# A change to a kernel

A Trainium2 kernel in Tile for eight cores. Each change is traced through the code before it is run; then its result is given, and at the end why.

## The inputs

From the reference program:

~~~python
kernel_name = 'mk_macaron_d2_jaxref_r8_523bbe'
~~~

The reference program's inputs, by name, type and shape, before any split over the cores:

~~~text
L0_attn_x: bfloat16 [2, 1024, 256]
L0_attn_w_qkv: bfloat16 [768, 256]
L0_attn_w_proj: bfloat16 [256, 256]
L0_ffn_w_fc: bfloat16 [640, 256]
L0_ffn_w_proj: bfloat16 [256, 640]
L1_attn_wq: bfloat16 [256, 256]
L1_attn_wk: bfloat16 [256, 64]
L1_attn_wv: bfloat16 [256, 64]
L1_attn_wo: bfloat16 [256, 256]
L1_ffn_w1: bfloat16 [1024, 256]
L1_ffn_b1: bfloat16 [1024]
L1_ffn_w2: bfloat16 [256, 1024]
L1_ffn_b2: bfloat16 [256]
~~~

## The kernel

This version passes the check below.

~~~python
import concourse.bass as bass
from concourse import mybir
F32 = mybir.dt.float32
BF = mybir.dt.bfloat16
I32 = mybir.dt.int32
ALU = mybir.AluOpType
ACT = mybir.ActivationFunctionType
AX = mybir.AxisListType
def input_shard_spec():
    return {}
def kernel(tc, ins, outs):
    nc = tc.nc
    out = outs[0]
    with (
        tc.sbuf_pool(name="const", bufs=1) as cpool,
        tc.sbuf_pool(name="work", bufs=2) as wpool,
    ):
        Kernel(tc, nc, ins, out, cpool, wpool).run()
def steps(gens, order):
    for k in order.split():
        next(gens[k], None)
class Kernel:
    def __init__(self, tc, nc, ins, out, cpool, wpool):
        self.tc, self.nc, self.ins, self.out = tc, nc, ins, out
        self.c, self.w = cpool, wpool
    def ct(self, shape, dt, name):
        return self.c.tile(shape, dt, name=name)
    def wt(self, shape, dt, name, bufs=2):
        return self.w.tile(shape, dt, name=name, tag=name, bufs=bufs)
    def big(self, shape, dt=F32):
        return self.pp.tile(shape, dt, name="big", tag="big", bufs=2)
    def s1(self, shape, dt=F32):
        return self.pp.tile(shape, dt, name="s1", tag="s1", bufs=4)
    def st(self, shape, dt=F32):
        return self.pp.tile(shape, dt, name="st", tag="st", bufs=self.stb)
    def pv(self, shape, dt=F32):
        return self.pp.tile(shape, dt, name="pv", tag="pv", bufs=1)
    def misc(self, shape, dt=F32):
        return self.st(shape, dt)
    def run(self):
        self.loads()
        x4 = {}
        with self.tc.psum_pool(name="psum", bufs=1) as self.pp:
            self.stb, self.two = 3, True
            self.front(x4)
        for t in range(2):
            self.exchange(t)
        with self.tc.psum_pool(name="psum1", bufs=1) as self.pp:
            self.stb, self.two = 3, False
            with self.tc.manual_schedule(engines={mybir.EngineType.PE, mybir.EngineType.DVE, mybir.EngineType.Activation}):
                self.attn1(x4)
    def front(self, x4):
        nc = self.nc
        E = mybir.EngineType
        xa, xb = {}, {}
        yT = self.ct([128, 2, 16, 2, 8], BF, "yT")
        with self.tc.manual_schedule(engines={E.PE, E.DVE, E.Activation, E.Pool}):
            g = {
                "x": self.ffn0(self.x2[0], xb, 0, True), "y": self.ffn0(self.x2[1], xb, 1, True),
                "p": self.prep_ffn1(),
            }
            self.startup(xa, g)
            g.update({"a": self.attn0(0, xa, yT), "b": self.attn0(1, xa, yT), "d": self.dummies()})
            steps(g, "a b a b a b a b a b x y a b a b x y p a b a b x y a b a b a b a b p a b a b a b x y d a b x y p")
            nc.scalar.activation(out=self.warm[:], in_=self.last_e, func=ACT.Gelu)
            g.update({"m": self.mid(0, yT, xb, x4), "n": self.mid(1, yT, xb, x4)})
            steps(g, "m n m n m n m n m n m n p m n p m n m n m n m n p p p p m n m n m m n n m n m n m n m n d m n m n m n m n")
            for k in g.values():
                for _ in k:
                    pass
            nc.scalar.activation(out=self.warm[:], in_=self.last_r, func=ACT.Exp)
    def mid(self, t, yT, xb, x4):
        x2 = yield from self.l0_proj(t, yT, xb)
        r = {}
        yield from self.ffn0(x2, r, 0)
        x = yield from self.ffn1(r[0], f"x4_{t}")
        x4[t] = x
        self.x4done.append(t)
        yield from self.kv_send(t, x)
    def dummies(self):
        while len(self.x4done) < 2:
            src = self.wqkvT
            ps = self.pv([128, 512])
            for _ in range(6):
                self.nc.tensor.matmul(ps[:], lhsT=self.ident[:], rhs=src[:, 0, 0:512], start=True, stop=True)
            yield 0
    def startup(self, xa, g):
        nc = self.nc
        self.x4done = []
        self.consts_a()
        s1 = self.abs_sum(self.wfc, "fc", False)
        s2 = self.abs_sum(self.wpr, "pr", False)
        self.consts_b()
        self.alloc_l1()
        self.wfcT = self.ct([128, 2, 640], BF, "wfcT")
        self.wprT = self.ct([128, 5, 256], BF, "wprT")
        self.wqkvT = self.ct([128, 2, 768], BF, "wqkvT")
        self.wqrep = self.ct([128, 2, 16, 8, 16], BF, "wqrep")
        f = [self.ffn0(self.x1[t], xa, t) for t in range(2)]
        am1, thr1 = self.thresholds(s1, 640 * 256, 1e-5, 0.7, "fc")
        am2, thr2 = self.thresholds(s2, 640 * 256, 1e-5, 0.7, "pr")
        self.ternary(self.wfc[:].rearrange("p a b -> p (a b)"), thr1)
        for kt in range(2):
            self.transpose_kt(self.wfc, self.wfcT, [kt], self.st([128, 1, 640], BF))
        steps({"f": f[0], "h": f[1]}, "f h f h f h")
        tern_pr = self.ternary_steps(self.wpr[:].rearrange("p a b -> p (a b)"), thr2)
        next(tern_pr)
        steps(g, "p p")
        next(f[0])
        next(f[1])
        for _ in tern_pr:
            pass
        self.c0 = self.ct([128, 1], F32, "c0")
        nc.vector.tensor_scalar(out=self.c0[:], in0=am1[:], scalar1=am1[:, 0:1], scalar2=0.5, op0=ALU.mult, op1=ALU.mult)
        nc.vector.tensor_scalar(out=self.c0[:], in0=self.c0[:], scalar1=am2[:, 0:1], scalar2=None, op0=ALU.mult)
        next(f[0])
        self.transpose_kt(self.wpr, self.wprT, [0, 1, 2], self.st([128, 3, 256], BF))
        self.transpose_kt(self.wpr, self.wprT, [3, 4], self.pv([128, 2, 256], BF))
        steps(g, "p p")
        next(f[1])
        steps(g, "x y x y x y")
        next(f[0])
        for kt in range(2):
            self.transpose_kt(self.wqkv, self.wqkvT, [kt], self.st([128, 1, 768], BF))
        next(f[1])
        next(f[0])
        next(f[1])
        for kt in range(2):
            nc.vector.tensor_copy(
                out=self.wqrep[:, kt],
                in_=self.wqkvT[:, kt, 0:256].rearrange("p (i d) -> p i d", d=16).unsqueeze(2).broadcast_to([128, 16, 8, 16]),
            )
        next(f[0])
        next(f[1])
        steps(g, "p p p p")
    def loads(self):
        nc = self.nc
        ins = {k: (a[:, :, :] if len(a.shape) == 3 else a[:, :] if len(a.shape) == 2 else a[:]) for k, a in self.ins.items()}
        x = ins["L0_attn_x"]
        def load(eng, name, key, shape, n=None):
            t = self.ct(shape, BF, name)
            src = ins[key] if n is None else ins[key].rearrange("(n p) d -> p n d", p=128)
            eng.dma_start(out=t[:], in_=src)
            return t
        sy, sc, g = nc.sync, nc.scalar, nc.gpsimd
        self.wfc = load(sy, "wfc", "L0_ffn_w_fc", [128, 5, 256], 5)
        self.wpr = load(sc, "wpr", "L0_ffn_w_proj", [128, 2, 640], 2)
        self.warm = self.ct([128, 1], F32, "warm")
        nc.vector.memset(self.warm[:], 0.0)
        nc.scalar.activation(out=self.warm[:], in_=self.warm[:], func=ACT.Exp)
        pid = sy.partition_id()
        b, cc = pid // 4, pid % 4
        xf = x.flatten_outer_dims()
        x1 = self.ct([128, 2, 256], BF, "x1")
        sy.dma_start(out=x1[:], in_=xf[bass.ds(pid * 256, 256), :].rearrange("(t p) d -> p t d", p=128))
        self.wqkv = load(sy, "wqkv", "L0_attn_w_qkv", [128, 6, 256], 6)
        xv = x.rearrange("b (i c t) d -> b c i t d", c=4, t=16)
        x2 = self.ct([128, 2, 256], BF, "x2")
        for t in range(2):
            src = xv[bass.ds(b, 1), bass.ds(cc, 1), t * 8 : (t + 1) * 8]
            sy.dma_start(out=x2[:, t, :], in_=src[0, 0])
        self.x1 = [x1[:, t, :] for t in range(2)]
        self.x2 = [x2[:, t, :] for t in range(2)]
        self.w1 = load(sy, "w1", "L1_ffn_w1", [128, 8, 256], 8)
        self.w2 = load(sy, "w2", "L1_ffn_w2", [128, 2, 1024], 2)
        self.wp0 = load(sy, "wp0", "L0_attn_w_proj", [128, 2, 256], 2)
        self.b1 = self.ct([128, 1024], BF, "b1")
        self.b2 = self.ct([128, 256], BF, "b2")
        nc.vector.memset(self.b1[:], 0.0)
        nc.vector.memset(self.b2[:], 0.0)
        sy.dma_start(out=self.b1[0:1, :], in_=ins["L1_ffn_b1"].unsqueeze(0))
        sy.dma_start(out=self.b2[0:1, :], in_=ins["L1_ffn_b2"].unsqueeze(0))
        self.wq = load(sy, "wq", "L1_attn_wq", [128, 2, 256], 2)
        self.wk = load(sy, "wk", "L1_attn_wk", [128, 2, 64], 2)
        self.wv = load(sy, "wv", "L1_attn_wv", [128, 2, 64], 2)
        self.wo = self.ct([64, 4, 256], BF, "wo")
        wov = ins["L1_attn_wo"].rearrange("(j h d) e -> h j d e", h=4, d=8)
        for h in range(4):
            sy.dma_start(out=self.wo[:, h, :], in_=wov[h])
    def iota(self, name, shape, pat, base=0, cm=0, dt=F32):
        return self._iota(name, shape, pat, base, cm, dt)
    def eq(self, name, shape, pat, col, dt=BF):
        r = self.iota(name + "_r", shape, pat)
        o = self.ct(shape, dt, name)
        self.nc.vector.tensor_scalar(out=o[:], in0=r[:], scalar1=col[:, 0:1], scalar2=None, op0=ALU.is_equal)
        return o
    def eqp(self, name, shape, pat, col, dt=BF):
        r = self.iota(name + "_r", shape, pat)
        o = self.ct(shape, dt, name)
        self.nc.gpsimd.tensor_scalar(out=o[:], in0=r[:], scalar1=col[:, 0:1], scalar2=None, op0=ALU.is_equal)
        return o
    def consts_a(self):
        v, g = self.nc.vector, self.nc.gpsimd
        self.pf = self.iota("pf", [128, 1], [[0, 1]], 0, 1)
        self.ident = self.eq("ident", [128, 128], [[1, 128]], self.pf)
        self.onesf = self.ct([128, 128], F32, "onesf")
        g.memset(self.onesf[:], 1.0)
        self.nhalf = self.ct([128, 1], F32, "nhalf")
        g.memset(self.nhalf[:], -0.5)
        pi = self.iota("pi", [128, 1], [[0, 1]], 0, 1, I32)
        def icol(name, s1, op0, s2=None, op1=None):
            a = self.ct([128, 1], I32, name + "_i")
            if op1 is None:
                v.tensor_scalar(out=a[:], in0=pi[:], scalar1=s1, scalar2=None, op0=op0)
            else:
                v.tensor_scalar(out=a[:], in0=pi[:], scalar1=s1, scalar2=s2, op0=op0, op1=op1)
            f = self.ct([128, 1], F32, name)
            v.tensor_copy(out=f[:], in_=a[:])
            return f
        self.ic = {}
        self.ic['p15'] = icol("p15", 15, ALU.bitwise_and)
        self.ic['pd16'] = icol("pd16", 4, ALU.logical_shift_right)
        self.ic['p31'] = icol("p31", 31, ALU.bitwise_and)
        self.ic['p24'] = icol("p24", 24, ALU.bitwise_and)
        self.ic['p16s'] = icol("p16s", 16, ALU.bitwise_and, 2, ALU.logical_shift_left)
    def consts_b(self):
        nc = self.nc
        v = g = nc.gpsimd
        p15 = self.ic['p15']
        pd16 = self.ic['pd16']
        self.maskA = self.eqp("maskA", [128, 256], [[1, 16], [0, 16]], p15)
        self.maskU = self.eqp("maskU", [128, 128], [[1, 8], [0, 16]], pd16)
        self.onesblk = self.eqp("onesblk", [128, 8], [[1, 8]], pd16)
        self.maskAf = self.eqp("maskAf", [128, 16], [[1, 16]], p15, F32)
        self.maskUf = self.eqp("maskUf", [128, 8], [[1, 8]], pd16, F32)
        self.p15 = p15
        p31 = self.ic['p31']
        p24 = self.ic['p24']
        p16s = self.ic['p16s']
        tq = self.ct([128, 1], F32, "tq")
        v.tensor_tensor(out=tq[:], in0=p15[:], in1=p16s[:], op=ALU.add)
        self.iq = self.eqp("iq", [128, 128], [[0, 4], [1, 32]], p31)
        def colmask(name, val):
            o = self.ct([128, 1], F32, name)
            v.tensor_scalar(out=o[:], in0=p24[:], scalar1=float(val), scalar2=None, op0=ALU.is_equal)
            return o
        self.mlK, self.mlQ, self.onesK = colmask("mlK", 8), colmask("mlQ", 16), colmask("onesK", 24)
        self.tq = tq
        self.wr = self.iota("wr", [128, 224], [[16, 7], [64, 2], [1, 16]], -48)
        self.ones1 = self.ct([128, 128], BF, "ones1")
        g.memset(self.ones1[:], 1.0)
    def consts_c(self):
        v = self.nc.vector
        pidv = v.partition_id()
        cc = pidv % 4
        self.negm = self.ct([128, 128], BF, "negm")
        v.tensor_scalar(out=self.negm[:], in0=self.wr[:, bass.ds(96 - cc * 32, 128)], scalar1=self.tq[:, 0:1], scalar2=-1e30, op0=ALU.is_gt, op1=ALU.mult)
        self.slot = (pidv // 4) * 4
    def _iota(self, name, shape, pat, base, cm, dt):
        t = self.ct(shape, dt, name)
        kw = {} if dt == I32 else {"allow_small_or_imprecise_dtypes": True}
        self.nc.gpsimd.iota(t[:], pattern=pat, base=base, channel_multiplier=cm, **kw)
        return t
    def abs_sum(self, w, name, on_act):
        nc = self.nc
        flat = w[:].rearrange("p a b -> p (a b)")
        s = self.ct([128, 2], F32, name + "_s")
        hf = flat.shape[1] // 2
        nc.vector.tensor_reduce(out=s[:, 0:1], in_=flat[:, 0:hf], axis=AX.X, op=ALU.add, apply_absolute_value=True)
        junk = self.wt([128, 640], BF, "junk", 1)
        nc.scalar.activation(out=junk[:, :hf], in_=flat[:, hf:], func=ACT.Abs, accum_out=s[:, 1:2])
        nc.vector.tensor_reduce(out=s[:, 0:1], in_=s[:], axis=AX.X, op=ALU.add)
        return s
    def abs_sum_act(self, w, name):
        flat = w[:].rearrange("p a b -> p (a b)")
        s = self.ct([128, 4], F32, name + "_s")
        for i in range(4):
            junk = self.wt([128, 640], BF, "junk", 1)
            self.nc.scalar.activation(out=junk[:, :512], in_=flat[:, i * 512 : (i + 1) * 512], func=ACT.Abs, accum_out=s[:, i : i + 1])
            yield 0
        return s
    def thresholds(self, s, n, eps, k, name):
        nc = self.nc
        ps = self.st([128, 1])
        nc.tensor.matmul(ps[:], lhsT=self.onesf[:], rhs=s[:, 0:1], start=True, stop=True)
        am = self.ct([128, 1], F32, name + "_am")
        nc.vector.tensor_scalar(out=am[:], in0=ps[:], scalar1=1.0 / n, scalar2=eps, op0=ALU.mult, op1=ALU.max)
        thr = self.ct([128, 2], F32, name + "_thr")
        nc.vector.tensor_scalar(out=thr[:, 0:1], in0=am[:], scalar1=k, scalar2=None, op0=ALU.mult)
        nc.vector.tensor_scalar(out=thr[:, 1:2], in0=am[:], scalar1=-k, scalar2=None, op0=ALU.mult)
        return am, thr
    def ternary(self, w, thr, on_pool=False):
        for _ in self.ternary_steps(w, thr, on_pool):
            pass
    def ternary_steps(self, w, thr, on_pool=False):
        nc = self.nc
        n = w.shape[1]
        a = self.wt([128, 1280], BF, "tern_a", 2)
        b = self.wt([128, 1280], BF, "tern_b", 2)
        nc.vector.tensor_scalar(out=a[:, :n], in0=w, scalar1=thr[:, 0:1], scalar2=None, op0=ALU.is_gt)
        yield 0
        nc.vector.tensor_scalar(out=b[:, :n], in0=w, scalar1=thr[:, 1:2], scalar2=None, op0=ALU.is_lt)
        (nc.gpsimd if on_pool else nc.vector).tensor_tensor(out=w, in0=a[:, :n], in1=b[:, :n], op=ALU.subtract)
    def transpose_kt(self, w, o, kts, ps):
        nc = self.nc
        A = w.shape[1]
        for k, kt in enumerate(kts):
            for a in range(A):
                nc.tensor.transpose(ps[:, k, a * 128 : (a + 1) * 128], w[:, a, kt * 128 : (kt + 1) * 128], self.ident[:])
        nc.scalar.copy(out=o[:, kts[0] : kts[-1] + 1, :], in_=ps[:])
    def prep_ffn1(self):
        self.wp0T = self.ct([128, 2, 256], BF, "wp0T")
        self.w1T = self.ct([128, 2, 1024], BF, "w1T")
        self.w2T = self.ct([128, 8, 256], BF, "w2T")
        w1f, w2f = self.w1[:].rearrange("p a b -> p (a b)"), self.w2[:].rearrange("p a b -> p (a b)")
        s1 = yield from self.abs_sum_act(self.w1, "w1")
        s2 = yield from self.abs_sum_act(self.w2, "w2")
        for s in (s1, s2):
            self.nc.vector.tensor_reduce(out=s[:, 0:1], in_=s[:], axis=AX.X, op=ALU.add)
        am1, thr1 = self.thresholds(s1, 1024 * 256, 1e-8, 0.5, "w1")
        am2, thr2 = self.thresholds(s2, 1024 * 256, 1e-8, 0.5, "w2")
        yield 0
        self.transpose_kt(self.wp0, self.wp0T, [0, 1], self.pv([128, 2, 256], BF))
        yield 0
        for i in range(2):
            self.ternary(w1f[:, i * 1024 : (i + 1) * 1024], thr1, True)
        self.prep_l1attn()
        yield 0
        for i in range(2):
            self.ternary(w2f[:, i * 1024 : (i + 1) * 1024], thr2)
            yield 0
        for kt in range(2):
            self.transpose_kt(self.w1, self.w1T, [kt], self.pv([128, 1, 1024], BF))
            yield 0
        for q in range(2):
            self.transpose_kt(self.w2, self.w2T, [4 * q + k for k in range(4)], self.pv([128, 4, 256], BF))
            yield 0
    def prep_l1attn(self):
        nc = self.nc
        self.consts_c()
        for kt in range(2):
            for grp in range(2):
                src = self.wq[:, kt, grp * 128 : (grp + 1) * 128].rearrange("p (j h d) -> p h j d", j=4, h=4)
                srk = self.wk[:, kt, grp * 32 : (grp + 1) * 32].rearrange("p (j d) -> p j d", j=4)
                for rep in range(3):
                    nc.gpsimd.tensor_copy(out=self.wqA[:, kt, grp, :, :, rep * 8 : rep * 8 + 8], in_=src)
                    nc.gpsimd.tensor_copy(out=self.wkA[:, kt, grp, :, rep * 8 : rep * 8 + 8], in_=srk)
        nc.gpsimd.tensor_copy(out=self.wvP[:], in_=self.wv[:].rearrange("p k (j d) -> p k d j", d=8))
    def alloc_l1(self):
        g = self.nc.gpsimd
        self.wqA = self.ct([128, 2, 2, 4, 4, 32], BF, "wqA")
        self.wkA = self.ct([128, 2, 2, 4, 32], BF, "wkA")
        g.memset(self.wqA[:], 0.0)
        g.memset(self.wkA[:], 0.0)
        self.wvP = self.ct([128, 2, 8, 8], BF, "wvP")
        self.KT = self.ct([128, 2, 8, 128], BF, "KT")
        self.V = self.ct([128, 8, 8, 32], BF, "V")
        g.memset(self.V[:], 0.0)
        g.memset(self.V[:, :, :, 8:9], 1.0)
        self.Qt = [self.ct([128, 2, 512], BF, f"Qt{t}") for t in range(2)]
        self.KV = [self.ct([128, 3, 128], BF, f"KV{t}") for t in range(2)]
        self.KVall = [self.ct([128, 8, 384], BF, f"KVall{t}") for t in range(2)]
        self.Mst = [self.ct([128, 4, 128], BF, f"Mst{i}") for i in range(4)]
        for m in self.Mst:
            g.memset(m[:], 0.0)
        for t in range(2):
            g.memset(self.KV[t][64:128, 2, :], 0.0)
    def stats(self, x):
        nc = self.nc
        st = self.wt([128, 6], F32, "bnst", 6)
        nc.vector.bn_stats(out=st[:], in_=x)
        mv = self.wt([128, 2], F32, "bnmv", 6)
        nc.vector.bn_aggr(out=mv[:], in_=st[:])
        return mv
    def rstd(self, mv, name="rs"):
        nc = self.nc
        rs = self.wt([128, 1], F32, name, 4)
        ve = self.wt([128, 1], F32, name + "_v", 4)
        nc.vector.tensor_scalar(out=ve[:], in0=mv[:, 1:2], scalar1=1e-5, scalar2=None, op0=ALU.add)
        nc.gpsimd.tensor_tensor(out=rs[:], in0=ve[:], in1=self.nhalf[:], op=ALU.pow)
        return rs
    def tr2(self, xn, copy=None):
        nc = self.nc
        ps = self.st([128, 2, 128], BF)
        for kt in range(2):
            nc.tensor.transpose(ps[:, kt, :], xn[:, kt * 128 : (kt + 1) * 128], self.ident[:])
        xnT = self.wt([128, 2, 128], BF, "xnT", 4)
        (copy or nc.vector.tensor_copy)(out=xnT[:], in_=ps[:])
        return xnT
    def ln(self, x, gap=False):
        nc = self.nc
        mv = yield from self.stats_steps(x)
        rs = self.rstd(mv)
        if gap:
            yield 1
        xn = self.wt([128, 256], BF, "xn", 4)
        nc.vector.tensor_scalar(out=xn[:], in0=x, scalar1=mv[:, 0:1], scalar2=rs[:, 0:1], op0=ALU.subtract, op1=ALU.mult)
        return xn
    def stats_steps(self, x):
        nc = self.nc
        st = self.wt([128, 6], F32, "bnst", 6)
        nc.vector.bn_stats(out=st[:], in_=x)
        yield 0
        mv = self.wt([128, 2], F32, "bnmv", 6)
        nc.vector.bn_aggr(out=mv[:], in_=st[:])
        yield 0
        return mv
    def center(self, x):
        mv = yield from self.stats_steps(x)
        xn = self.wt([128, 256], BF, "xn", 4)
        self.nc.vector.tensor_scalar(out=xn[:], in0=x, scalar1=mv[:, 0:1], scalar2=None, op0=ALU.subtract)
        return xn, mv
    def inv_var(self, mv, scale):
        nc = self.nc
        r2 = self.wt([128, 1], F32, "r2", 6)
        nc.vector.tensor_scalar(out=r2[:], in0=mv[:, 1:2], scalar1=1e-5, scalar2=None, op0=ALU.add)
        nc.vector.reciprocal(out=r2[:], in_=r2[:])
        nc.vector.tensor_scalar(out=r2[:], in0=r2[:], scalar1=scale, scalar2=None, op0=ALU.mult)
        return r2
    def ffn0(self, x, res, key, side=False):
        nc = self.nc
        xn, mv = yield from self.center(x)
        yield 0
        xnT = self.tr2(xn, nc.scalar.copy if side else None)
        yield 0
        h = self.big([128, 5, 128])
        for n in range(5):
            for kt in range(2):
                nc.tensor.matmul(h[:, n, :], lhsT=self.wfcT[:, kt, n * 128 : (n + 1) * 128], rhs=xnT[:, kt, :], start=kt == 0, stop=kt == 1)
        r = self.wt([128, 5, 128], BF, "ffr")
        nc.scalar.activation(out=r[:], in_=h[:], func=ACT.Relu)
        yield 0
        r2 = self.wt([128, 5, 128], BF, "ffr2")
        if side:
            nc.scalar.activation(out=r2[:], in_=r[:], func=ACT.Square)
        else:
            nc.vector.tensor_tensor(out=r2[:], in0=r[:], in1=r[:], op=ALU.mult)
        sc = self.inv_var(mv, self.c0[:, 0:1])
        yield 0
        y = self.st([128, 256])
        for n in range(5):
            nc.tensor.matmul(y[:], lhsT=r2[:, n, :], rhs=self.wprT[:, n, :], start=n == 0, stop=n == 4)
        yield 0
        xo = self.wt([128, 256], F32, "xres", 6)
        nc.vector.scalar_tensor_tensor(out=xo[:], in0=y[:], scalar=sc[:, 0:1], in1=x, op0=ALU.mult, op1=ALU.add)
        res[key] = xo[:]
        yield 0
    def ffn1(self, x, name):
        xn = yield from self.ln(x)
        h = self.ffn1_bias()
        yield 0
        xnT = self.tr2(xn)
        yield 0
        return (yield from self.ffn1_core(x, xnT, h, name, F32, 0))
    def ffn1_bias(self):
        if self.two:
            t = self.big([128, 8, 128])
            h = [t[:, 0:4], t[:, 4:8]]
        else:
            h = [self.s1([128, 4, 128])[:] for _ in range(2)]
        for n in range(8):
            self.nc.tensor.matmul(h[n // 4][:, n % 4, :], lhsT=self.b1[:, n * 128 : (n + 1) * 128], rhs=self.ones1[:], start=n % 4 == 0, stop=False, skip_group_check=True)
        return h
    def ffn1_core(self, x, xnT, h, name, odt, gap):
        nc = self.nc
        r = self.wt([128, 8, 128], BF, "f1r")
        for hf in range(2):
            for n in range(hf * 4, hf * 4 + 4):
                for kt in range(2):
                    nc.tensor.matmul(h[hf][:, n % 4, :], lhsT=self.w1T[:, kt, n * 128 : (n + 1) * 128], rhs=xnT[:, kt, :], start=False, stop=kt == 1, skip_group_check=True)
            nc.scalar.activation(out=r[:, hf * 4 : hf * 4 + 4, :], in_=h[hf], func=ACT.Gelu)
            self.last_r = r[:, 7, 0:1]
            yield gap
        y = self.st([128, 256])
        nc.tensor.matmul(y[:], lhsT=self.ones1[:], rhs=self.b2[:], start=True, stop=False)
        for n in range(8):
            nc.tensor.matmul(y[:], lhsT=r[:, n, :], rhs=self.w2T[:, n, :], start=False, stop=n == 7)
        xo = self.ct([128, 256], odt, name)
        nc.vector.scalar_tensor_tensor(out=xo[:], in0=y[:], scalar=0.5, in1=x, op0=ALU.mult, op1=ALU.add)
        yield gap
        return xo[:]
    def attn0(self, t, xa, yT):
        nc = self.nc
        xn, mv = yield from self.center(xa[t])
        yield 0
        xnT = self.tr2(xn)
        yield 0
        W = self.wqkvT
        kv = self.st([128, 512])
        kps, vps = kv[:, 0:256].rearrange("p (a b) -> p a b", a=2), kv[:, 256:512]
        for jt in range(2):
            for kt in range(2):
                nc.tensor.matmul(kps[:, jt, :], lhsT=W[:, kt, 256 + jt * 128 : 256 + (jt + 1) * 128], rhs=xnT[:, kt, :], start=kt == 0, stop=kt == 1)
        for kt in range(2):
            nc.tensor.matmul(vps, lhsT=xnT[:, kt, :], rhs=W[:, kt, 512:768], start=kt == 0, stop=kt == 1)
        KTt = self.wt([128, 2, 128], BF, "a0k")
        nc.scalar.copy(out=KTt[:], in_=kps)
        Vt = self.wt([128, 16, 16], BF, "a0v")
        nc.scalar.copy(out=Vt[:].rearrange("p a b -> p (a b)"), in_=vps)
        yield 0
        Vx = self.wt([128, 16, 16, 16], BF, "a0vx")
        mA = self.maskA[:].rearrange("p (a d) -> p a d", a=16)
        def vx(eng, a0, a1):
            eng.tensor_tensor(
                out=Vx[:, :, a0:a1, :],
                in0=Vt[:].unsqueeze(2).broadcast_to([128, 16, a1 - a0, 16]),
                in1=mA[:, a0:a1, :].unsqueeze(1).broadcast_to([128, 16, a1 - a0, 16]), op=ALU.mult,
            )
        Q = self.wt([128, 16, 128], BF, "a0q")
        for half in range(2):
            qps = self.big([128, 8, 128])
            for i8 in range(8):
                i = half * 8 + i8
                for kt in range(2):
                    lhs = self.wqrep[:, kt, i].rearrange("p j d -> p (j d)")
                    nc.tensor.matmul(qps[:, i8, :], lhsT=lhs, rhs=xnT[:, kt, :], start=kt == 0, stop=kt == 1)
            nc.scalar.copy(out=Q[:, half * 8 : (half + 1) * 8, :], in_=qps[:])
            vx(*((nc.gpsimd, 8, 13) if half == 0 else (nc.vector, 0, 4)))
            yield 0
        sps = self.st([128, 16, 16])
        for half in range(2):
            for jt in range(2):
                pr = self.wt([128, 8, 128], BF, "a0p", 4)
                nc.vector.tensor_tensor(
                    out=pr[:],
                    in0=Q[:, half * 8 : (half + 1) * 8, :],
                    in1=KTt[:, jt, :].unsqueeze(1).broadcast_to([128, 8, 128]),
                    op=ALU.mult,
                )
                for i8 in range(8):
                    nc.tensor.matmul(sps[:, half * 8 + i8, jt * 8 : (jt + 1) * 8], lhsT=pr[:, i8, :], rhs=self.onesblk[:], start=True, stop=True)
            yield 0
            if half == 0:
                for a in range(13, 16):
                    nc.scalar.activation(out=Vx[:, :, a, :], in_=Vt[:], func=ACT.Copy, scale=self.maskAf[:, a : a + 1])
                rs = self.rstd(mv, "rs0")
                r2q = self.inv_var(mv, 0.25)
                yield 0
        vx(nc.vector, 4, 8)
        m = self.wt([128, 16], F32, "a0m")
        nc.vector.tensor_reduce(out=m[:], in_=sps[:], axis=AX.X, op=ALU.max)
        yield 0
        s = self.wt([128, 16, 16], F32, "a0s")
        nc.vector.tensor_tensor(out=s[:], in0=sps[:], in1=m[:].unsqueeze(2).broadcast_to([128, 16, 16]), op=ALU.subtract)
        yield 0
        e = self.wt([128, 16, 16], F32, "a0e")
        nc.scalar.activation(out=e[:], in_=s[:], func=ACT.Exp, scale=r2q[:, 0:1])
        self.last_e = e[:, 0, 0:1]
        yield 0
        l = self.wt([128, 16], F32, "a0l")
        nc.vector.tensor_reduce(out=l[:], in_=e[:], axis=AX.X, op=ALU.add)
        yield 0
        nc.vector.reciprocal(out=l[:], in_=l[:])
        nc.vector.tensor_scalar(out=l[:], in0=l[:], scalar1=rs[:, 0:1], scalar2=None, op0=ALU.mult)
        P = self.wt([128, 16, 16], BF, "a0P")
        nc.vector.tensor_tensor(out=P[:].rearrange("p j i -> p i j"), in0=e[:], in1=l[:].unsqueeze(2).broadcast_to([128, 16, 16]), op=ALU.mult)
        yield 0
        R = self.wt([128, 16, 8, 16], BF, "a0R")
        for u in (6, 7):
            nc.scalar.activation(out=R[:, :, u, :], in_=P[:], func=ACT.Copy, scale=self.maskUf[:, u : u + 1])
        nc.vector.tensor_tensor(
            out=R[:, :, 0:6, :],
            in0=P[:].unsqueeze(2).broadcast_to([128, 16, 6, 16]),
            in1=self.maskU[:].rearrange("p (u i) -> p u i", u=8)[:, 0:6].unsqueeze(1).broadcast_to([128, 16, 6, 16]),
            op=ALU.mult,
        )
        yield 0
        ops = self.st([128, 2, 8, 16])
        for half in range(2):
            for j in range(16):
                nc.tensor.matmul(
                    ops[:, half].rearrange("p u i -> p (u i)"),
                    lhsT=Vx[:, j, half * 8 : (half + 1) * 8, :].rearrange("p a d -> p (a d)"),
                    rhs=R[:, j].rearrange("p u i -> p (u i)"),
                    start=j == 0,
                    stop=j == 15,
                )
        for half in range(2):
            nc.scalar.copy(out=yT[:, half, :, t, :], in_=ops[:, half].rearrange("p u i -> p i u"))
        yield 0
    def l0_proj(self, t, yT, xb):
        nc = self.nc
        z = self.st([128, 256])
        for half in range(2):
            nc.tensor.matmul(
                z[:],
                lhsT=yT[:, half, t * 8 : (t + 1) * 8].rearrange("p i a b -> p (i a b)"),
                rhs=self.wp0T[:, half, :],
                start=half == 0,
                stop=half == 1,
            )
        xo = self.wt([128, 256], F32, "xres", 6)
        nc.vector.tensor_tensor(out=xo[:], in0=z[:], in1=xb[t], op=ALU.add)
        yield 0
        return xo[:]
    def kv_send(self, t, x):
        nc, tc = self.nc, self.tc
        xn = yield from self.ln(x)
        yield 0
        xnT = self.tr2(xn)
        yield 0
        kps = self.st([128, 3, 128])
        for grp in range(2):
            for kt in range(2):
                nc.tensor.matmul(kps[:, grp, :], lhsT=self.wkA[:, kt, grp].rearrange("p j r -> p (j r)"), rhs=xnT[:, kt, :], start=kt == 0, stop=kt == 1)
        for kt in range(2):
            nc.tensor.matmul(kps[0:64, 2, :], lhsT=self.wvP[:, kt].rearrange("p d j -> p (d j)"), rhs=xnT[:, kt, :], start=kt == 0, stop=kt == 1)
        KV = self.KV[t]
        ak = self.wt([128, 2, 128], BF, "ak")
        nc.scalar.activation(out=ak[:], in_=kps[:, 0:2, :], func=ACT.Copy, scale=self.mlK[:, 0:1])
        nc.vector.scalar_tensor_tensor(out=KV[:, 0:2, :], in0=kps[:, 0:2, :], scalar=self.onesK[:, 0:1], in1=ak[:], op0=ALU.add, op1=ALU.subtract)
        nc.scalar.copy(out=KV[0:64, 2, :], in_=kps[0:64, 2, :])
        yield 0
        for grp in range(2):
            qps = self.st([128, 4, 128])
            for h in range(4):
                for kt in range(2):
                    nc.tensor.matmul(qps[:, h, :], lhsT=self.wqA[:, kt, grp, h].rearrange("p j r -> p (j r)"), rhs=xnT[:, kt, :], start=kt == 0, stop=kt == 1)
            aq = self.wt([128, 4, 128], BF, "aq")
            nc.scalar.activation(out=aq[:], in_=qps[:], func=ACT.Copy, scale=self.mlQ[:, 0:1])
            nc.vector.tensor_tensor(
                out=self.Qt[t][:, grp].rearrange("p (g h q) -> p h g q", g=4, h=4),
                in0=qps[:].rearrange("p h (g q) -> p h g q", g=4),
                in1=aq[:].rearrange("p h (g q) -> p h g q", g=4),
                op=ALU.subtract,
            )
            yield 0
    def exchange(self, t):
        tc = self.tc
        ev, KV = self.KVall[t], self.KV[t]
        mine = KV[:].rearrange("p a b -> p (a b)")
        with tc.collective(replica_groups=[list(range(8))], shared_outs=[ev[:]], sems=1) as cc:
            (recv,) = cc.sems
            inc = cc.remote_dma_broadcast_einops(ev[:], mine, remote_sem=recv, repeat="R p f -> S p R f")
            cc.wait_inc(recv, inc, acquire=[ev[:]])
    def kv_recv(self, t):
        nc = self.nc
        ev = self.KVall[t]
        for s in range(2):
            nc.vector.tensor_copy(
                out=self.KT[:, s, t * 4 : (t + 1) * 4, :].rearrange("p g (c q) -> p g c q", c=4),
                in_=ev[:, bass.ds(self.slot, 4), s * 128 : (s + 1) * 128].rearrange("p c (g q) -> p g c q", g=4),
            )
        VT = self.wt([64, 4, 128], BF, "VT")
        nc.vector.tensor_copy(
            out=VT[:].rearrange("p g (c q) -> p g c q", c=4),
            in_=ev[0:64, bass.ds(self.slot, 4), 256:384].rearrange("p c (g q) -> p g c q", g=4),
        )
        return VT
    def v_tr(self, t, VT):
        nc = self.nc
        vps = self.st([128, 4, 64], BF)
        for g in range(4):
            nc.tensor.transpose(vps[:, g, :], VT[:, g, :], self.ident[0:64, 0:64])
        nc.vector.tensor_copy(
            out=self.V[:, t * 4 : (t + 1) * 4, :, 0:8],
            in_=vps[:].rearrange("p g (d j) -> p g j d", j=8),
        )
    def s_items(self, t, grp, gs):
        nc = self.nc
        KT, Qt, Mst = self.KT[:, grp], self.Qt[t][:, grp], self.Mst[2 * t + grp]
        g0 = 4 * t
        items = []
        def mm(S, g, j, lo, hi):
            r = slice(32 * j, 32 * j + 32)
            last = 128 * (g0 + g + 1)
            diag = hi == last
            nc.tensor.matmul(S[:, 0 : hi - lo], lhsT=Qt[r, g * 128 : (g + 1) * 128], rhs=KT[r].rearrange("p a b -> p (a b)")[:, lo:hi], start=True, stop=not diag)
            return diag
        def mm_mask(S, j, n):
            r = slice(32 * j, 32 * j + 32)
            nc.tensor.matmul(S[:, n - 128 : n], lhsT=self.iq[r, :], rhs=self.negm[r, :], start=False, stop=True)
        def mcols(g):
            return Mst[:, g, :].rearrange("p (j r) -> p j r", r=32)[:, :, 24]
        def tile(g, js, lo, hi, dst):
            def fn():
                n = hi - lo
                Ss = [self.s1([128, 512]) for _ in js]
                ds = [mm(S, g, j, lo, hi) for S, j in zip(Ss, js)]
                for S, j, d in zip(Ss, js, ds):
                    if d:
                        mm_mask(S, j, n)
                for k, S in enumerate(Ss):
                    nc.vector.tensor_reduce(out=dst[:, k : k + 1], in_=S[:, 0:n], axis=AX.X, op=ALU.max, negate=True)
            items.append((len(js) * (hi - lo) * 1.04e-3 + 0.07, fn))
        if t == 0:
            for g in gs:
                n = 128 * (g + 1)
                for jp in range(2):
                    tile(g, [2 * jp, 2 * jp + 1], 0, n, mcols(g)[:, 2 * jp : 2 * jp + 2])
        else:
            for g in gs:
                mt = self.wt([128, 2, 4], F32, "mt", 4)
                n = 128 * (g0 + g + 1)
                for ch, (lo, hi) in enumerate(((0, 512), (512, n))):
                    for jp in range(2):
                        tile(g, [2 * jp, 2 * jp + 1], lo, hi, mt[:, ch, 2 * jp : 2 * jp + 2])
                c, f = items[-1]
                def comb(f=f, mt=mt, g=g):
                    f()
                    nc.vector.tensor_tensor(out=mcols(g), in0=mt[:, 0, :], in1=mt[:, 1, :], op=ALU.min)
                items[-1] = (c + 0.07, comb)
        return items
    def q_item(self, t, grp, gs):
        nc = self.nc
        Mst, Qt = self.Mst[2 * t + grp], self.Qt[t][:, grp]
        n, c0 = 128 * len(gs), 128 * gs[0]
        mps = self.st([128, n])
        nc.tensor.matmul(mps[:], lhsT=self.ident[:], rhs=Qt[:, c0 : c0 + n], start=True, stop=False)
        for k, g in enumerate(gs):
            nc.tensor.matmul(mps[:, k * 128 : (k + 1) * 128], lhsT=Mst[:, g, :], rhs=self.ident[:], start=False, stop=k == len(gs) - 1)
        Qa = self.wt([128, 256], BF, "Qa", 4)
        nc.scalar.copy(out=Qa[:, 0:n], in_=mps[:])
        return Qa
    def e_quads(self, t, grp, gs):
        kbs = list(range(4 * t + gs[-1] + 1))
        w = 4 // len(gs)
        return [kbs[i : i + w] for i in range(0, len(kbs), w)]
    def e_item(self, t, grp, gs, pack, j, Qa, other=False):
        nc = self.nc
        KT = self.KT[:, grp]
        g0 = 4 * t
        r = slice(32 * j, 32 * j + 32)
        S = (self.s1 if other else self.st)([128, 512])
        off, spans = 0, []
        for kb in pack:
            k0 = min(k for k, g in enumerate(gs) if g0 + g >= kb)
            c0 = 128 * k0
            n = 128 * len(gs) - c0
            diag = kb == g0 + gs[k0]
            nc.tensor.matmul(S[:, off : off + n], lhsT=KT[r, kb, :], rhs=Qa[r, c0 : c0 + n], start=True, stop=not diag)
            if diag:
                nc.tensor.matmul(S[:, off : off + 128], lhsT=self.negm[r, :], rhs=self.iq[r, :], start=False, stop=True)
            spans.append((kb, c0, off, n))
            off += n
        P = self.wt([128, 512], BF, "P", 14)
        nc.scalar.activation(out=P[:, 0:off], in_=S[:, 0:off], func=ACT.Exp, scale=8.0 ** -0.5)
        return P, spans
    def pv_quad(self, YL, grp, gs, Ps, first, last):
        nc = self.nc
        nsp = len(Ps[0][1])
        for k in range(nsp):
            for j in range(4):
                P, spans = Ps[j]
                kb, c0, off, n = spans[k]
                nc.tensor.matmul(
                    YL[32 * j : 32 * j + 32, gs[0] * 128 + c0 : gs[0] * 128 + c0 + n],
                    lhsT=self.V[:, kb, grp * 4 + j, :], rhs=P[:, off : off + n],
                    start=first and k == 0, stop=last and k == nsp - 1, skip_group_check=True,
                )
    def attn1(self, x):
        nc = self.nc
        phases = [(0, grp, gs) for grp in range(2) for gs in ((0, 1), (2, 3))]
        phases += [(1, 0, (g,)) for g in range(4)] + [(1, 1, (g,)) for g in (3, 2, 1, 0)]
        left = {(t, grp): sum(p[:2] == (t, grp) for p in phases) for t in range(2) for grp in range(2)}
        S = []
        for i, p in enumerate(phases):
            its = self.s_items(*p)
            S += [(i, f, k == len(its) - 1) for k, (c, f) in enumerate(its)]
        E = []
        for i, p in enumerate(phases):
            packs = self.e_quads(*p)
            for k, pk in enumerate(packs):
                for h in range(2):
                    E.append((i, pk, h, k == 0, k == len(packs) - 1))
        Qas, YL, yn, quad = {}, {}, {}, {}
        delayed, held = [], []
        cnt = 0
        def later(n, fn):
            delayed.append((cnt + n, fn))
        def pv(p, Ps, firstq, lastq):
            t, grp, gs = p
            key = (t, grp)
            first = key not in YL
            if first:
                YL[key] = self.pv([128, 512])
            self.pv_quad(YL[key], grp, gs, Ps, first, lastq)
            left[key] -= lastq
            if left[key] == 0:
                ys = self.wt([128, 512], BF, "ys", 2)
                nc.scalar.copy(out=ys[:], in_=YL[key][:])
                later(1, lambda: norm(key, ys))
        def norm(key, ys):
            t, grp = key
            yq = self.st([128, 4, 4, 32], BF)
            for g in range(4):
                nc.tensor.transpose(yq[:, g].rearrange("p j r -> p (j r)"), ys[:, g * 128 : (g + 1) * 128], self.ident[:])
            rl = self.wt([128, 4, 4], F32, "rl", 2)
            nc.vector.reciprocal(out=rl[:], in_=yq[:, :, :, 8])
            if grp == 0:
                yn[t] = self.wt([128, 4, 2, 32], BF, "yn", 2)
            nc.vector.tensor_tensor(
                out=yn[t][:, :, grp, :].rearrange("p g (j d) -> p g j d", d=8),
                in0=yq[:, :, :, 0:8], in1=rl[:].unsqueeze(3).broadcast_to([128, 4, 4, 8]), op=ALU.mult,
            )
            if grp == 1:
                fs = self.finish_steps(t, x[t], yn[t])
                if t == 1:
                    self.last = fs
                else:
                    later(1, lambda: runstep(fs))
        def runstep(fs):
            n = next(fs, None)
            if n == "last":
                held.append(fs)
            elif n is not None:
                later(max(n, 1), lambda: runstep(fs))
        def pump(force=False):
            while True:
                due = [d for d in delayed if force or d[0] <= cnt]
                if not due:
                    return
                d = due[0]
                delayed.remove(d)
                d[1]()
        def qfn(i):
            qa = self.q_item(*phases[i])
            later(1, lambda: Qas.__setitem__(i, qa))
        VTs = {}
        def recv(t):
            VTs[t] = self.kv_recv(t)
            later(2, lambda: self.v_tr(t, VTs[t]))
        si = ei = 0
        recv(0)
        while si < len(S) or ei < len(E):
            jp = None
            if si < len(S):
                i, f, last = S[si]
                if phases[i][0] == 1 and 1 not in VTs:
                    recv(1)
                f()
                si += 1
                if last:
                    later(2, lambda i=i: qfn(i))
            if ei < len(E) and E[ei][0] in Qas:
                i, pk, h, fq, lq = E[ei]
                ei += 1
                p = phases[i]
                ps = quad.setdefault((i, pk[0]), {})
                js = [2, 3] if h == 0 else [0, 1]
                rest = len(E) - ei
                for k, j in enumerate(js):
                    ps[j] = self.e_item(p[0], p[1], p[2], pk, j, Qas[i], k == 1 and si == len(S) and rest >= 4)
                if rest in (3, 1):
                    next(held[0])
                if h == 1:
                    later(2, lambda p=p, q=[ps[j] for j in range(4)], fq=fq, lq=lq: pv(p, q, fq, lq))
            cnt += 1
            pump()
        while any(left.values()):
            cnt += 1
            pump()
        assert len(delayed) == 1
        next(held[0])
        delayed.pop()[1]()
        g = {"A": held[0], "B": self.last}
        steps(g, "A B B B B B A B B B A B B B B")
    def finish_steps(self, t, x, Y):
        nc = self.nc
        yps = self.st([64, 4, 128], BF)
        for g in range(4):
            nc.tensor.transpose(yps[:, g, :], Y[:, g].rearrange("p a b -> p (a b)"), self.ident[:])
        yt = self.wt([64, 4, 4, 32], BF, "yt")
        nc.vector.tensor_copy(out=yt[:].rearrange("p h g q -> p g h q"), in_=yps[:].rearrange("p g (h q) -> p g h q", h=4))
        yield 3
        z = self.st([128, 256])
        for h in range(4):
            nc.tensor.matmul(z[:], lhsT=yt[:, h].rearrange("p g q -> p (g q)"), rhs=self.wo[:, h, :], start=h == 0, stop=h == 3)
        xo = self.ct([128, 256], F32, f"x5_{t}")
        nc.vector.tensor_tensor(out=xo[:], in0=z[:], in1=x, op=ALU.add)
        x = xo[:]
        yield 1
        xn = yield from self.ln(x, True)
        yield 1
        if t == 0:
            xnT = self.tr2(xn)
            yield "last"
        h = self.ffn1_bias()
        yield 1
        if t == 1:
            xnT = self.tr2(xn)
            yield 1
        r = self.wt([128, 8, 128], BF, "f1r")
        def gelu(hf):
            nc.scalar.activation(out=r[:, hf * 4 : hf * 4 + 4, :], in_=h[hf], func=ACT.Gelu)
        for hf in range(2):
            for n in range(hf * 4, hf * 4 + 4):
                for kt in range(2):
                    nc.tensor.matmul(h[hf][:, n % 4, :], lhsT=self.w1T[:, kt, n * 128 : (n + 1) * 128], rhs=xnT[:, kt, :], start=False, stop=kt == 1, skip_group_check=True)
            if t == 1:
                gelu(hf)
            yield 1
        if t == 0:
            gelu(0)
            gelu(1)
            yield 1
        y = self.st([128, 256])
        nc.tensor.matmul(y[:], lhsT=self.ones1[:], rhs=self.b2[:], start=True, stop=False)
        for n in range(8):
            nc.tensor.matmul(y[:], lhsT=r[:, n, :], rhs=self.w2T[:, n, :], start=False, stop=n == 7)
        if t == 0:
            yield 1
        xo = self.ct([128, 256], BF, f"x6_{t}")
        nc.vector.scalar_tensor_tensor(out=xo[:], in0=y[:], scalar=0.5, in1=x, op0=ALU.mult, op1=ALU.add)
        self.emit_out(t, xo[:])
        yield 1
    def emit_out(self, t, x):
        nc, tc = self.nc, self.tc
        ev = nc.dram_tensor(f"gather{t}", [8, 128, 256], BF)[:, :, :]
        with tc.collective(replica_groups=[list(range(8))], shared_outs=[ev], sems=1) as cc:
            (recv,) = cc.sems
            inc = cc.remote_dma_broadcast_einops(ev, x, remote_sem=recv, repeat="R p f -> S R p f")
            cc.wait_inc(recv, inc, acquire=[ev])
        ov = self.out[:, :, :].rearrange("b (i c t) d -> b i c (t d)", c=4, t=16)
        src = ev.rearrange("(b c) (i t) d -> b i c (t d)", c=4, t=16)
        for b, eng in enumerate((nc.sync, nc.scalar) if t else (nc.sync, nc.sync)):
            eng.dma_start(out=ov[b, t * 8 : (t + 1) * 8], in_=src[b])
~~~

## The check

Each version is built for the chip and then run in the instruction-level simulator with its race detector on. The run must end, and the outputs must be finite and agree with the reference within bounds. A version can fail by a data race, a semaphore race, a deadlock, NaN or inf, wrong values, a read of memory that it has not written, or a refusal by the build. The simulator fills memory that was never written with NaN and refuses most reads of bytes that still belong to an earlier tile. Tile gives a tile its slot at its first write; tiles of one tag take their slots in the order in which the code first writes them, while other ready work may be reordered; a deadlock over slots is found when the kernel is built.

## Change 1, to the kernel above

~~~diff
--- before.py
+++ after.py
@@ -896,12 +896,12 @@
         yield 1
     def emit_out(self, t, x):
         nc, tc = self.nc, self.tc
-        ev = nc.dram_tensor(f"gather{t}", [8, 128, 256], BF)[:, :, :]
+        ev = self.wt([128, 16, 16, 16], BF, "a0vx")[0:64].rearrange("p a b d -> p a (b d)")
         with tc.collective(replica_groups=[list(range(8))], shared_outs=[ev], sems=1) as cc:
             (recv,) = cc.sems
-            inc = cc.remote_dma_broadcast_einops(ev, x, remote_sem=recv, repeat="R p f -> S R p f")
+            inc = cc.remote_dma_broadcast_einops(ev, x, remote_sem=recv, repeat="R (i t) f -> S (i R) t f", sizes={"t": 16})
             cc.wait_inc(recv, inc, acquire=[ev])
         ov = self.out[:, :, :].rearrange("b (i c t) d -> b i c (t d)", c=4, t=16)
-        src = ev.rearrange("(b c) (i t) d -> b i c (t d)", c=4, t=16)
+        src = ev.rearrange("(i b c) t d -> b i c (t d)", b=2, c=4)
         for b, eng in enumerate((nc.sync, nc.scalar) if t else (nc.sync, nc.sync)):
             eng.dma_start(out=ov[b, t * 8 : (t + 1) * 8], in_=src[b])
~~~

### Trace

1. Hunks in order.
   - `ev` changes from a DRAM tensor [8, 128, 256] to the lower 64 partitions of a work-pool tile with tag `a0vx`, viewed as [64, 16, 256].
   - The broadcast pattern becomes `"R (i t) f -> S (i R) t f"` with t = 16.
   - `src` becomes `(i b c) t d -> b i c (t d)` on that SBUF view.
   - The names `cc`, `recv` and `inc` stay, as do both output `dma_start` calls.

2. Space and shape. In `attn0`, `Vx = self.wt([128, 16, 16, 16], BF, "a0vx")` has 16·16·16·2 = 8192 bytes per partition and two buffers. The new tile has the same shape, dtype and tag, so the pool does not grow. The view has 16·256·2 = 8192 bytes on 64 partitions, 512 KiB in all. Eight ranks send 128·512 bytes = 64 KiB each, also 512 KiB. The counts agree.

3. Slots. Tag `a0vx` is written by Vx for t = 0 and t = 1, then by the two gathers. Can gather 0 wait on a slot that is never freed? The last readers of Vx are the `ops` matmuls, `lhsT=Vx[:, j, ...]`, which end in `front`, before both exchanges and `attn1`. Gather 0 and gather 1 then hold one slot each, and no fifth tile of the tag follows. No cycle arises over this tag.

4. Peer writes. Could a peer write this core's slot while Vx is still being read? `shared_outs=[ev]` declares the destination, and a collective's ready signals are awaited by its peers. Moreover, `exchange` already needs each core's KV, which depends on that core's attn0 and its Vx matmuls. Each core has therefore finished its Vx reads before its K/V reach a peer's `attn1`. That dependency orders the remote writes after the old reads.

5. Broadcast mapping. Source partition p = 16·i + t goes to destination partition 8·i + R, free offset 256·t.
   - p = 0 on rank 0 goes to partition 0, offset 0.
   - p = 70 (i = 4, t = 6) on rank 5 goes to partition 37, offset 1536.
   - p = 127 on rank 7 goes to partition 63, offset 3840.

   Ranks never overlap, and all 64 rows are filled. On the destination, i steps 8 partitions in the leading dim, while t and f stay within the row. On the source, (i t) is one uniform walk over 128 partitions, so it can stay a single partition dim. How the helper lowers it is not printed.

6. Semaphore. Each gather opens its own collective with `sems=1` and waits with `cc.wait_inc(recv, inc, acquire=[ev])`. The output DMAs read `ev` after that acquire. The bytes per sender are unchanged, and whether `inc` follows the new pattern is the helper's own return value. No second wait shares the semaphore.

7. Output, logical mapping. `src[b, i, c]` names partition 8·i + 4·b + c, which is rank R = 4·b + c, and free data (t d). `ov[b, t*8 + i, c]` wants token rows for the same i and c. For b = 1, i = 7, c = 3 it names partition 63, the last row. The indices as a flat map are right.

8. Output, physical access. Are the dims of `src[b]` legal for a DMA reading SBUF? With a row of 4096 elements the pattern is [8 rows, 8], [1 row, 4], [1, 4096]. The second dim, c, steps a whole partition. Dims i and c cannot merge, because 4 rows of c do not fill the step of 8. The Trainium skill's DMA page states that an SBUF-side pattern whose non-leading dim steps whole partitions builds and runs but mis-addresses: the partition comes from dim 0 only, and later steps go along that partition's row. Its exemption is for a destination walked through a shape register, and this is a source.

9. Following that for b = 0, i = 0: c = 0 reads partition 0, bytes 0 to 8191 of the tile. c = 1 reads partition 0 at byte 8192 past the tile start, beyond the tile's own 8192 bytes. c = 3 reaches byte 24576. Those bytes belong to the neighbouring slot or another tag. Three of every four row blocks come from outside `ev`. The older `src` was DRAM, where c may step freely, so this exposure is new. No other printed DMA has two unmergeable partition dims on SBUF.

10. Weighing. Slots, peer ordering and the flat mapping close. The unclosed point is the output `dma_start` from `src[b]`, certain on every schedule if the partition rule is honoured. It would first appear as a read outside the tile, otherwise as wrong values. Whether `dma_start` splits such a pattern is not shown, which leaves a sizeable chance of a pass. The forecast is a failing read of another tile's bytes.

Verdict before the run: it reads memory that it has not written, or goes out of bounds (chance of passing: 42 in 100).

### Result

The version read memory that it had not written, or went out of bounds.

~~~text
concourse.bass_interp.WorkerFailure: Worker process crashed during simulation: 1 (exit code 1), 3 (exit code 1), 4 (exit code 1), 5 (exit code 1), 6 (exit code 1), 7 (exit code 1), 8 (exit code 1)
Worker 1 raised ValueError: a0vx_2709: access pattern [[32768, 8], [1, 16384]] at element offset 0, with 2-byte elements, spans bytes [0, 32768) of each partition, counted from the tensor's first byte there, but the tensor's bytes there are [0, 8192). On trn2 a run past the end does not wrap into the next partition: it lands on whatever is allocated after the tensor in the same one. Keep the access inside the tensor, or allocate one tensor that covers the whole range
(The other workers' errors are in this exception's `raised`, and on stderr.)
~~~

## Trying a fix

Steps 8 and 9 found it: a0vx_2709 is `ev`, [32768, 8] is i in dim 0, and [1, 16384] is c merged with (t d), hence 32768 bytes against 8192. Each output DMA can fix c, leaving i as its only partition dim.

~~~diff
--- before.py
+++ after.py
@@ -905,3 +905,4 @@
         src = ev.rearrange("(i b c) t d -> b i c (t d)", b=2, c=4)
         for b, eng in enumerate((nc.sync, nc.scalar) if t else (nc.sync, nc.sync)):
-            eng.dma_start(out=ov[b, t * 8 : (t + 1) * 8], in_=src[b])
+            for c in range(4):
+                eng.dma_start(out=ov[b, t * 8 : (t + 1) * 8, c], in_=src[b, :, c])
~~~

With b and c fixed, the source is 8 rows in dim 0, 8 partitions apart, and a run of 4096 elements, exactly 8192 bytes. Partition 8*i + 4*b + c still meets the matching output rows, and four DMAs replace each one. The remaining risk is the broadcast's source, where i and t both walk partitions: the helper may lower that wrongly and give wrong values. The message names only the gather tile, so a pass is more likely. Chance of passing: 77 in 100.

The patched version passed the check.

The pass confirms that a source with only i over partitions and 4096 elements per row stays inside `ev`, and that the broadcast with i and t both on the source partitions gives right values in the simulator; the patched version was not run on a chip. The patch cures the fault and keeps the gather in SBUF. It gives up one DMA per b for four, eight in place of two per gather.

## Why change 1 failed

The deciding rule stands in the message and in the Trainium skill's DMA page: an SBUF-side DMA takes its partition from dim 0 only and does not wrap at the row end. The two agree, and the page measured it on trn2, so a chip would send unrelated bytes to the output. Before the change these lines were protected because `ev` was `nc.dram_tensor`, where c may step like any other dim.

The trace in hindsight. The forecast was right. Steps 8 and 9 decided it, and both hold. The result settles the doubt in step 10, whether `dma_start` splits such a pattern: it was passed on with c merged into the inner run, and refused. Step 5 left the helper's lowering of the broadcast open; the patched version keeps that broadcast and passed, so the mapping worked out there holds in the simulator. Step 9's owner of the bytes past the tile was a guess, which neither run settles.

To carry over. When a change moves a DMA operand from DRAM to SBUF, write its pattern as step and count per dim and check that only dim 0 steps partitions (the exemption for a destination walked through a shape register, in step 8, aside) and that every later run stays inside the tile's bytes per partition.
